# A change to a kernel

A Trainium2 kernel in raw Bass. Each change is traced through the code before it is run; then its result is given, and at the end why.

## The inputs

From the reference program:

~~~python
kernel_name = 'mk_adaln_d2_jaxref_r4_621a87'
~~~

The reference program's inputs, by name, type and shape:

~~~text
L0_attn_x: float32 [4, 1024, 256]
L0_attn_W_in: float32 [256, 1024]
L0_attn_conv_w: float32 [512, 4]
L0_attn_conv_b: float32 [512]
L0_attn_W_x: float32 [512, 33]
L0_attn_dt_w: float32 [512]
L0_attn_dt_b: float32 [512]
L0_attn_A_log: float32 [512, 16]
L0_attn_D: float32 [512]
L0_attn_W_out: float32 [512, 256]
L0_ffn_Wr: float32 [256, 8]
L0_ffn_W1: float32 [8, 256, 384]
L0_ffn_W2: float32 [8, 384, 256]
L0_ffn_W3: float32 [8, 256, 384]
L0_c: float32 [4, 256]
L0_wmod: float32 [256, 1536]
L1_attn_Wqkv: float32 [3072, 256]
L1_attn_Wo: float32 [256, 1024]
L1_ffn_gate_w: float32 [16, 256]
L1_ffn_w1: float32 [16, 256, 512]
L1_ffn_w2: float32 [16, 512, 256]
L1_c: float32 [4, 256]
L1_wmod: float32 [256, 1536]
~~~

## The kernel

This version passes the check below. Parts that the changes do not touch are left out, as marked.

~~~python
from contextlib import ExitStack
import numpy as np
import concourse.bass as bass
from concourse import mybir
ALU = mybir.AluOpType
ACT = mybir.ActivationFunctionType
F32 = mybir.dt.float32
U32, I32 = mybir.dt.uint32, mybir.dt.int32
AX_X = mybir.AxisListType.X
P = 128
B, T, E = 4, 1024, 256
TILES = B * T // P
TPB = T // P
KE = E // P
# ... lines 15 to 17 left out
CH = 512
CPB = T // CH
CT = CH // P
# ... lines 21 to 28 left out
HEADS, DH = 8, 128
# ... lines 30 to 57 left out
def phase_prepare(nc, d, sh):
    with ExitStack() as ctx:
        sb = lambda name, shape: ctx.enter_context(nc.sbuf_tensor(name, shape, F32))
        sem = ctx.enter_context(Semaphores(nc, "prep_"))
# ... lines 62 to 64 left out
        rows = sb("rows", [P, 2, 6, E])
# ... lines 66 to 70 left out
        rows_ready, rows_out, chain = sem("rows_ready"), sem("rows_out"), sem("chain")
# ... lines 72 to 74 left out
        def _(sp):
# ... lines 76 to 91 left out
            sp.dma_start(d["mod_rows"].rearrange("l j b e -> b l j e"), rows[0:B]).then_inc(rows_out, 16)
# ... lines 93 to 95 left out
        def _(pool):
            nc.gpsimd.memset(sh.zeros[:], 0.0)
            nc.gpsimd.memset(sh.ident[:], 0.0).then_inc(ident_set, 1)
# ... lines 99 to 118 left out
        def _(dve):
# ... lines 120 to 138 left out
            dve.sem_inc(rows_ready, 1)
# ... lines 140 to 147 left out
def finish_stats(nc, dve, link, sh, std_ready, rstd_wait):
# ... lines 149 to 153 left out
    link(nc.vector.tensor_tensor(sh.var[:], s[:, :, 2], s[:, :, 5], ALU.add))
    link(nc.vector.tensor_scalar(sh.dif[:], sh.dif[:], 0.25, EPS_LN, ALU.mult, ALU.add))
    nc.vector.scalar_tensor_tensor(out=sh.var[:], in0=sh.var[:], scalar=1.0 / E, in1=sh.dif[:],
                                   op0=ALU.mult, op1=ALU.add).then_inc(std_ready, 1)
    dve.wait_ge(rstd_wait, 1)
    link(nc.vector.reciprocal(sh.rstd[:], sh.var[:]))
def load_mods(sp, d, sh, layer, part, mods_in):
    sp.dma_start(sh.mods[:], d["mod_rows"][layer, 3 * part:3 * part + 3].partition_broadcast(P)).then_inc(mods_in, 16)
# ... lines 162 to 181 stand in the diff
        half_ready, row_ready, turn_done, turn_copied = sem("half_ready"), sem("row_ready"), sem("turn_done"), sem("turn_copied")
        stored = [sem(f"stored{i}") for i in range(CPB)]
        block = ctx.enter_context(nc.Block())
        @block.sync
        def _(sp):
            load_mods(sp, d, sh, layer, 0, mods_in)
            with sp.Fori(0, B) as b:
                for th in range(CPB):
                    sp.wait_ge(turn_copied, b * TPB + (th + 1) * CT + 4)
                    sp.dma_start(d["h_turned"][bass.ds(b * CPB + th, 1)].rearrange("o p k t -> (o p) k t"),
                                 h_chunk[:, th]).then_inc(stored[th], 16)
            for th in range(CPB):
                sp.wait_ge(stored[th], 16 * B + 1)
        @block.scalar
        def _(act):
            act.wait_ge(var_ready, 1)
            nc.scalar.activation(sh.var[:], sh.var[:], ACT.Sqrt).then_inc(std_ready, 1)
            with act.Fori(0, B) as b:
# ... lines 200 to 226 stand in the diff
        ps = lambda name, shape: ctx.enter_context(nc.psum_tensor(name, shape, F32))
        sem = ctx.enter_context(Semaphores(nc, "ss_"))
        x_main = sb("x_main", [P, 2, DC - 1 + CH])
        tail = sb("tail", [P, MD, DC - 1])
        x_conv = sb("x_conv", [P, 2, MD, CH])
        gate = sb("gate", [P, 2, MD, CH])
        delta = sb("delta", [P, 2, MD, CH])
# ... lines 234 to 252 left out
        S = {n: sem(n) for n in names}
        bc_loaded = [sem(f"bc_loaded{i}") for i in range(RING_B)]
        h_loaded = [sem("h_loaded0"), sem("h_loaded1")]
# ... lines 256 to 266 left out
        def _(sp):
            def store_rows(c):
                sp.wait_ge(S["bc_copied"], c + 1)
                sp.dma_start(d["bc_rows"][bass.ds(c, 1)].rearrange("o n t -> (o n) t"), bc_sb[0:2 * NS, :]).then_inc(S["bc_stored"], 16)
# ... lines 271 to 279 left out
            def load_h(c, b, p, first):
                if not first:
                    sp.wait_ge(S["proj_done"], c * 8 - 8)
                sp.dma_start(h_in[:, p], d["h_turned"][bass.ds(c, 1)].rearrange("o p k t -> (o p) k t")).then_inc(h_loaded[p], 16)
            def fill(c, g):
                rows, n, tiles = (d["slots0"], g, 3) if g < FILL0 // 3 else (d["slots1"], g - FILL0 // 3, 2)
                first_row = c * ((FILL0 if g < FILL0 // 3 else FILL1) * P) + n * tiles * P
                part = rows[bass.ds(first_row, tiles * P), :].rearrange("(a p) e -> p a e", p=P)
                sp.dma_start(part, zeros_over(tiles)).then_inc(S["filled"], 16)
# ... lines 289 to 299 left out
            for rows in (d["slots1"][FILL1 * P * B * CPB:], d["outs1"][EXPERTS1 * CAP1:]):
                sp.dma_start(rows.rearrange("(a p) e -> p a e", p=P), zeros_over(rows.shape[0] // P)).then_inc(S["filled"], 16)
# ... lines 302 to 475 left out
        def _(dve):
            def convolve(c, p, m, fresh):
# ... lines 478 to 492 left out
                nc.vector.tensor_copy(tail[:, m, :], xm[:, CH:]).then_inc(S["tail_kept"], 1)
            def finish_delta(c, p):
                dve.wait_ge(S["soft_ready"], c + 1)
                nc.vector.tensor_tensor(delta[:, p], delta[:, p], u[:, p], ALU.add).then_inc(S["delta_ready"], 1)
# ... lines 497 to 507 left out
            def outputs(c, b, th, s):
                g, m = s // MD, s % MD
                dve.wait_ge(S["scanned"], c * STEPS + s + 1)
                if th == 0:
                    nc.vector.tensor_copy(state[:, s, :], da[:, s % RING_A, :, CH - 1]).then_inc(S["states_kept"], 1)
# ... lines 513 to 516 left out
            def take_y(c, p, m):
                dve.wait_ge(S["summed"], (c + 1) * STEPS - MD + m + 1)
                nc.vector.scalar_tensor_tensor(out=u[:, p, m, :], in0=x_conv[:, p, m, :], scalar=sh.vecs[:, 3, m:m + 1],
                                               in1=y_ps[m][:], op0=ALU.mult, op1=ALU.add).then_inc(S["y_taken"], 1)
            def add_out(c, b, th, j):
                tile = c * CT + j
                dve.wait_ge(S["out_done"], c * CT + j + 1)
                nc.vector.tensor_tensor(gated[:, j % 2, :], out_ps[j % 2][:], sh.mods[:, 2, b, :], ALU.mult).then_inc(S["out_added"], 1)
                dve.wait_ge(S["out_added"], c * CT + j + 1)
                nc.vector.tensor_tensor(sh.x[:, tile, :], sh.x[:, tile, :], gated[:, j % 2, :], ALU.add).then_inc(S["out_chain"], 1)
                dve.wait_ge(S["out_chain"], c * CT + j + 1)
# ... lines 528 to 544 left out
            finish_delta(0, 0)
            chunks(dve, body)
            for m in range(MD):
                take_y(B * CPB - 1, 1, m)
            for j in range(CT):
# ... lines 550 to 564 stand in the diff
        rank = sb("rank", [P, TILES, NE])
        mask = sb("mask", [P, 2, TILES, NE])
        both = sb("both", [P, TILES, NE])
        iota_e = sb("iota_e", [P, TILES, NE])
        top = sb("top", [P, 2, TILES])
        idx = sb("idx", [P, TILES])
# ... lines 571 to 574 left out
        before = sb("before", [P, NE, TILES])
# ... lines 576 to 578 left out
        ends = sb("ends", [P, NE])
        offs = sb("offs", [P, NE])
        slot = sb("slot", [P, 2, TILES])
        valid = sb("valid", [P, 2, TILES])
        spare = sb("spare", [P, 1])
# ... lines 584 to 602 stand in the diff
                        sp.dma_start(sh.w13[:, e, i], d[name][e].rearrange("(k p) f -> p k f", p=P)).then_inc(sh.e0_w_in, 16)
                    sp.dma_start(sh.w2_0[:, e], d["L0_ffn_W2"][e].rearrange("(m p) f -> p m f", p=P)).then_inc(sh.e0_w_in, 16)
        @block.gpsimd
        def _(pool):
            nc.gpsimd.memset(tri[:], 1.0).then_inc(pool_chain, 1)
            nc.gpsimd.memset(ones[:], 1.0).then_inc(pool_chain, 1)
            pool.wait_ge(pool_chain, 2)
            nc.gpsimd.affine_select(out=tri[:], in_=tri[:], compare_op=ALU.is_gt, fill=0.0, base=0, pattern=[[1, P]],
                                    channel_multiplier=-1).then_inc(consts_ready, 1)
            nc.gpsimd.iota(iota_e[:], pattern=[[0, TILES], [1, NE]], base=0, channel_multiplier=0,
                           allow_small_or_imprecise_dtypes=True).then_inc(consts_ready, 1)
            nc.gpsimd.memset(run_on[:], 1.0).then_inc(pool_chain, 1)
            pool.wait_ge(pool_chain, 3)
            nc.gpsimd.memset(run_on[:, :, 0:1], 0.0).then_inc(consts_ready, 1)
            nc.gpsimd.iota(offs[:], pattern=[[CAP1, NE]], base=0, channel_multiplier=0,
                           allow_small_or_imprecise_dtypes=True).then_inc(consts_ready, 1)
            nc.gpsimd.iota(spare[:], pattern=[[0, 1]], base=EXPERTS1 * CAP1, channel_multiplier=1,
                           allow_small_or_imprecise_dtypes=True).then_inc(consts_ready, 1)
# ... lines 621 to 627 stand in the diff
                                                 in_=h_rows[:, i, :], in_offset=None).then_inc(scattered, 16)
            pool.wait_ge(scattered, 2 * TILES * 16)
        @block.scalar
        def _(act):
            act.wait_ge(var_ready, 1)
# ... lines 633 to 644 stand in the diff
                nc.scalar.activation(logits[:], logits[:], ACT.Sigmoid).then_inc(score_ready, 1)
            else:
                act.sem_inc(score_ready, 1)
                act.wait_ge(gap_ready, 1)
                nc.scalar.activation(sh.weight[:, 1], sh.weight[:, 1], ACT.Exp).then_inc(exp_ready, 1)
# ... lines 650 to 680 stand in the diff
            nc.tensor.matmul(tot_ps[:], ones[:], both[:], start=True, stop=True).then_inc(ranked, 1)
        @block.vector
        def _(dve):
# ... lines 684 to 699 stand in the diff
            values = logits
            for k in range(2):
                link(nc.vector.tensor_reduce(top[:, k], values[:], AX_X, ALU.max))
                link(nc.vector.tensor_tensor(cand[:], values[:], over(top[:, k]), ALU.is_lt))
                link(nc.vector.scalar_tensor_tensor(out=cand[:], in0=cand[:], scalar=float(NE), in1=iota_e[:], op0=ALU.mult, op1=ALU.add))
                link(nc.vector.tensor_reduce(idx[:], cand[:], AX_X, ALU.min))
                link(nc.vector.tensor_tensor(mask[:, k], iota_e[:], over(idx[:]), ALU.is_equal))
                if k == 0:
                    link(nc.vector.scalar_tensor_tensor(out=scores[:], in0=mask[:, 0], scalar=-3e38, in1=values[:], op0=ALU.mult, op1=ALU.add))
                    values = scores
            nc.vector.tensor_tensor(both[:], mask[:, 0], mask[:, 1], ALU.add).then_inc(masks_ready, 1)
            if layer == 0:
                nc.vector.tensor_tensor(sh.weight[:, 1], top[:, 1], top[:, 0], ALU.subtract).then_inc(gap_ready, 1)
            dve.wait_ge(ranked, 2)
# ... lines 714 to 742 left out
            if layer == 0:
                dve.wait_ge(exp_ready, 1)
# ... lines 745 to 754 left out
def phase_experts0(nc, d, sh):
    U = 4
    with ExitStack() as ctx:
        sb = lambda name, shape: ctx.enter_context(nc.sbuf_tensor(f"e0_{name}", shape, F32))
        ps = lambda name, shape: ctx.enter_context(nc.psum_tensor(f"e0_{name}", shape, F32))
        sem = ctx.enter_context(Semaphores(nc, "e0_"))
# ... lines 761 to 765 left out
        pt = sb("pt", [P, 2, MH0, P])
# ... lines 767 to 772 left out
        x_in, y_out = [sem(f"x_in{i}") for i in range(U)], [sem(f"y_out{i}") for i in range(U)]
# ... lines 774 to 905 left out
def phase_experts1(nc, d, sh):
    S1 = CAP1 // P
    HALF = CAP1 // 2
    with ExitStack() as ctx:
        sb = lambda name, shape: ctx.enter_context(nc.sbuf_tensor(f"e1_{name}", shape, F32))
        ps = lambda name, shape: ctx.enter_context(nc.psum_tensor(f"e1_{name}", shape, F32))
        sem = ctx.enter_context(Semaphores(nc, "e1_"))
# ... lines 913 to 957 left out
        def _(pe):
# ... lines 959 to 966 left out
            def hidden(e, r, q):
                pe.wait_ge(x_copied, (e + 1) * S1)
                pe.wait_ge(w1_in[r], q * 16 + 16)
                for n in range(NH):
                    m, part = n // 2, n % 2
# ... lines 972 to 995 left out
        def _(act):
            def body(e, r, q):
                for n in range(NH):
                    m, part = n // 2, n % 2
# ... lines 1000 to 1002 left out
                    nc.scalar.activation(hid[:, m, part * HALF:(part + 1) * HALF], h_ps[n % 4][:], ACT.Gelu).then_inc(h_act, 1)
# ... lines 1004 to 1022 left out
def phase_combine(nc, d, sh, layer, outs_name):
    R = 4
    with ExitStack() as ctx:
        sb = lambda name, shape: ctx.enter_context(nc.sbuf_tensor(f"cb{layer}_{name}", shape, F32))
        sem = ctx.enter_context(Semaphores(nc, f"cb{layer}_"))
        y = sb("y", [P, R, 2, E])
        tmp = sb("tmp", [P, 2, E])
        gathered = [sem(f"gathered{r}") for r in range(R)]
        x_ready, chain = sem("x_ready"), sem("chain")
        out_stored = sem("out_stored")
# ... lines 1033 to 1043 left out
        def _(dve):
            with dve.Fori(0, B) as b:
                for j in range(TPB):
                    tile, r, t = b * TPB + j, j % R, tmp[:, j % 2, :]
                    dve.wait_ge(gathered[r], b * (32 * TPB // R) + 32 * (j // R + 1))
                    nc.vector.tensor_scalar(t, y[:, r, 0, :], sh.weight[:, 0, bass.ds(tile, 1)], None, ALU.mult).then_inc(chain, 1)
                    dve.wait_ge(chain, tile * 3 + 1)
                    nc.vector.scalar_tensor_tensor(out=t, in0=y[:, r, 1, :], scalar=sh.weight[:, 1, bass.ds(tile, 1)], in1=t,
                                                   op0=ALU.mult, op1=ALU.add).then_inc(chain, 1)
                    dve.wait_ge(chain, tile * 3 + 2)
                    nc.vector.tensor_tensor(t, t, sh.mods[:, 2, b, :], ALU.mult).then_inc(chain, 1)
                    dve.wait_ge(chain, tile * 3 + 3)
                    nc.vector.tensor_tensor(sh.x[:, tile, :], sh.x[:, tile, :], t, ALU.add).then_inc(x_ready, 1)
# ... lines 1057 to 1062 left out
                out = token_tiles(d["out"])
                for b in range(B):
                    sp.wait_ge(x_ready, (b + 1) * TPB)
                    sp.dma_start(out[:, b * TPB:(b + 1) * TPB], sh.x[:, b * TPB:(b + 1) * TPB]).then_inc(out_stored, 16)
                sp.wait_ge(out_stored, 16 * B)
def phase_attention(nc, d, sh):
# ... lines 1069 to 1076 stand in the diff
        sem = ctx.enter_context(Semaphores(nc, "at_"))
        w_qkv = sh.w_qkv
        w_o = sb("w_o", [P, HEADS, E])
        pos = sb("pos", [P, T])
# ... lines 1081 to 1090 stand in the diff
        attn = sb("attn", [P, HEADS, T])
        small = sb("small", [P, 4, 4])
        gated = sb("gated", [P, 2, E])
        s_ps = [ps(f"s_ps{i}", [P, T]) for i in range(2)]
        pt_ps = [ps(f"pt_ps{i}", [P, CT, P]) for i in range(2)]
        o_ps = ps("o_ps", [P, P])
# ... lines 1097 to 1109 stand in the diff
            body(B - 1, True)
        @block.sync
        def _(sp):
            load_mods(sp, d, sh, 1, 0, S["mods_in"])
            sp.dma_start(gate0[:], d["mod_rows"][0, 5].partition_broadcast(P)).then_inc(S["mods_in"], 16)
            sp.dma_start(pos[:], d["posT"]).then_inc(S["pos_in"], 16)
            sp.dma_start(w_o[:], d["woT"].rearrange("(h p) e -> p h e", p=P)).then_inc(S["w_o_in"], 16)
        @block.gpsimd
        def _(pool):
# ... lines 1119 to 1126 left out
                fetch(i)
            nc.gpsimd.memset(hidden_pos[:], 0.0).then_inc(S["later_set"], 1)
            pool.wait_ge(S["later_set"], 1)
            nc.gpsimd.affine_select(out=hidden_pos[:], in_=hidden_pos[:], compare_op=ALU.is_ge, fill=-3e38, base=0,
                                    pattern=[[-1, P]], channel_multiplier=1).then_inc(S["later_set"], 1)
            for i in range(TPB, TILES):
# ... lines 1133 to 1173 stand in the diff
                        end = min((i + 1) * P, (part + 1) * CH)
                        last = nc.tensor.matmul(s_ps[n % 2][:, part * CH:end], qk[:, h % 2, 0, i * P:(i + 1) * P],
                                                qk[:, h % 2, 1, part * CH:end], start=True, stop=True)
                    last.then_inc(S["scored"], 1)
                def turn(n):
                    i = n % TPB
                    pe.wait_ge(S["normed"], b * N + n + 1)
                    for half in range(i // CT + 1):
                        pe.wait_ge(S[f"copied{half}"], (b * N + n + 1) if half == 0 else (b * (N // 2) + n // TPB * CT + i - CT + 1))
                        for j in range(half * CT, min(i + 1, (half + 1) * CT)):
                            last = nc.tensor.transpose(pt_ps[half][:, j % CT, :], probs[:, n % 3, j * P:(j + 1) * P], sh.ident[:])
                        last.then_inc(S[f"turned{half}"], 1)
                def weigh(n):
                    h, i = n // TPB, n % TPB
                    pe.wait_ge(S["copied0"], b * N + n + 2)
# ... lines 1189 to 1196 stand in the diff
                        pe.wait_ge(S["out_added"], b * TPB + t - 2)
                    for h in range(HEADS):
                        last = nc.tensor.matmul(bank(t)[:, 0:E], attn[:, h, t * P:(t + 1) * P], w_o[:, h, :],
                                                start=(h == 0), stop=(h == HEADS - 1))
# ... lines 1201 to 1211 stand in the diff
                    if n < N and n % TPB in PROJECT and n // TPB + 1 < HEADS:
                        project(n // TPB + 1, PROJECT.index(n % TPB))
                    if 2 <= n < N + 2:
                        turn(n - 2)
                    if not last_batch and TURN <= n < TURN + TPB:
                        turn_rows(b + 1, n - TURN)
                    if n >= 3:
                        weigh(n - 3)
                pe.wait_ge(S["attn_ready"], b * N + N + 1)
                for t in range(TPB):
                    output(t)
            batches(pe, batch)
        @block.scalar
        def _(act):
            def root(nb):
                act.wait_ge(S["var_ready"], nb + 1)
# ... lines 1228 to 1236 stand in the diff
            for j in range(TPB):
                copy_rows(0, j)
            def batch(b, last_batch):
                def exponential(n):
                    i = n % TPB
                    act.wait_ge(S["bias_ready"], b * N + n + 1)
                    if n >= 3:
                        act.wait_ge(S[f"turned{(n - 3) % TPB // CT}"],
                                    (b * N + n - 2) if (n - 3) % TPB < CT else (b * (N // 2) + (n - 3) // TPB * CT + (n - 3) % TPB - CT + 1))
                    nc.scalar.activation(probs[:, n % 3, 0:(i + 1) * P], s_ps[n % 2][:, 0:(i + 1) * P], ACT.Exp,
                                         bias=small[:, n % 4, 1:2], scale=SCALE, accum_out=small[:, n % 4, 2:3]).then_inc(S["exp_done"], 1)
                def copy_turned(n):
                    i = n % TPB
                    for half in range(i // CT + 1):
                        m = min(i + 1, (half + 1) * CT) - half * CT
                        act.wait_ge(S[f"turned{half}"], (b * N + n + 1) if half == 0 else (b * (N // 2) + n // TPB * CT + i - CT + 1))
# ... lines 1253 to 1262 stand in the diff
                    if not last_batch and COPY <= n < COPY + TPB:
                        copy_rows(b + 1, n - COPY)
                    if n < N:
                        exponential(n)
                    if not last_batch and n == ROOT:
                        root(b + 1)
            batches(act, batch)
        @block.vector
        def _(dve):
            STATS_OPS = 6
            def combine(nb, j):
                tile, r, t = nb * TPB + j, j % R, tmp[:, j % 2, :]
                dve.wait_ge(gathered[r], nb * (32 * TPB // R) + 32 * (j // R + 1))
                nc.vector.tensor_scalar(t, y[:, r, 0, :], sh.weight[:, 0, bass.ds(tile, 1)], None, ALU.mult).then_inc(S["combine_chain"], 1)
                dve.wait_ge(S["combine_chain"], tile * 3 + 1)
                nc.vector.scalar_tensor_tensor(out=t, in0=y[:, r, 1, :], scalar=sh.weight[:, 1, bass.ds(tile, 1)], in1=t,
                                               op0=ALU.mult, op1=ALU.add).then_inc(S["combine_chain"], 1)
                dve.wait_ge(S["combine_chain"], tile * 3 + 2)
                nc.vector.tensor_tensor(t, t, gate0[:, nb, :], ALU.mult).then_inc(S["combine_chain"], 1)
                dve.wait_ge(S["combine_chain"], tile * 3 + 3)
                nc.vector.tensor_tensor(sh.x[:, tile, :], sh.x[:, tile, :], t, ALU.add).then_inc(S["combined"], 1)
                dve.wait_ge(S["combined"], tile + 1)
                nc.vector.bn_stats(sh.stats[:, tile, :], sh.x[:, tile, :]).then_inc(S["stats_in"], 1)
            def variance(nb):
                at = bass.ds(nb * TPB, TPB)
                stat = lambda i: sh.stats[:, at, i]
                mean, dif, var = sh.mean[:, at], sh.dif[:, at], sh.var[:, at]
                count = [0]
                def link(ins):
                    count[0] += 1
                    ins.then_inc(S["stats_chain"], 1)
                    dve.wait_ge(S["stats_chain"], nb * STATS_OPS + count[0])
                dve.wait_ge(S["stats_in"], nb * TPB + TPB)
# ... lines 1296 to 1301 left out
                nc.vector.scalar_tensor_tensor(out=var, in0=var, scalar=1.0 / E, in1=dif, op0=ALU.mult, op1=ALU.add).then_inc(S["var_ready"], 1)
            def invert(nb):
                at = bass.ds(nb * TPB, TPB)
                dve.wait_ge(S["std_ready"], nb + 1)
                nc.vector.reciprocal(sh.rstd[:, at], sh.var[:, at]).then_inc(S["rstd_ready"], 1)
            def normalise_rows(nb, j):
                tile = nb * TPB + j
# ... lines 1309 to 1318 stand in the diff
                combine(0, j)
            variance(0)
            invert(0)
            for j in range(TPB):
                normalise_rows(0, j)
# ... lines 1324 to 1335 stand in the diff
                    dve.wait_ge(S["scored"], b * N + n + 1)
                    nc.vector.tensor_tensor(diagonal, diagonal, hidden_pos[:], ALU.add).then_inc(S["masked"], 1)
                    dve.wait_ge(S["masked"], b * N + n + 1)
                    nc.vector.reduce_max(small[:, n % 4, 0:1], s_ps[n % 2][:, 0:(i + 1) * P], AX_X).then_inc(S["max_taken"], 1)
                    dve.wait_ge(S["max_taken"], b * N + n + 1)
                    nc.vector.tensor_scalar(small[:, n % 4, 1:2], small[:, n % 4, 0:1], -SCALE, None, ALU.mult).then_inc(S["bias_ready"], 1)
                def normalise(n):
                    i = n % TPB
                    dve.wait_ge(S["exp_done"], b * N + n + 1)
                    nc.vector.reciprocal(small[:, n % 4, 3:4], small[:, n % 4, 2:3]).then_inc(S["inverted"], 1)
                    dve.wait_ge(S["inverted"], b * N + n + 1)
                    row = probs[:, n % 3, 0:(i + 1) * P]
                    nc.vector.tensor_scalar(row, row, small[:, n % 4, 3:4], None, ALU.mult).then_inc(S["normed"], 1)
                def keep(n):
# ... lines 1350 to 1357 stand in the diff
                    if not last_batch:
                        if n in ADD:
                            combine(b + 1, ADD.index(n))
                        if n == VAR:
                            variance(b + 1)
                        if n == INVERT:
                            invert(b + 1)
                        if NORM <= n < NORM + TPB:
                            normalise_rows(b + 1, n - NORM)
                    if n < N:
                        maximum(n)
# ... lines 1369 to 1375 stand in the diff
                    nc.vector.tensor_tensor(gated[:, t % 2, :], bank(t)[:, 0:E], sh.mods[:, 2, b, :], ALU.mult).then_inc(S["out_added"], 1)
                    dve.wait_ge(S["out_added"], tile + 2)
                    nc.vector.tensor_tensor(sh.x[:, tile, :], sh.x[:, tile, :], gated[:, t % 2, :], ALU.add).then_inc(S["chain"], 1)
                    dve.wait_ge(S["chain"], tile + 1)
                    nc.vector.bn_stats(sh.stats[:, tile, :], sh.x[:, tile, :])
# ... lines 1381 to 1402 left out
    sh = Shared()
    with ExitStack() as ctx:
        sb = lambda name, shape, dt=F32: ctx.enter_context(nc.sbuf_tensor(name, shape, dt))
        sh.x = sb("x", [P, TILES, E])
        sh.mods = sb("mods", [P, 3, B, E])
        sh.ident = sb("ident", [P, P])
        sh.zeros = sb("zeros", [P, E])
        sh.stats = sb("stats", [P, TILES, 6])
        sh.mean, sh.var, sh.rstd, sh.dif = (sb(name, [P, TILES]) for name in ("mean", "var", "rstd", "dif"))
        sh.slot_of = sb("slot_of", [P, 2, TILES], U32)
        sh.weight = sb("weight", [P, 2, TILES])
        sh.owner_i = sb("owner_i", [P, TILES0], I32)
# ... lines 1415 to 1489 left out
~~~

## The check

Each version is built for the chip and then run in the instruction-level simulator with its race detector on. The run must end, and the outputs must be finite and agree with the reference within bounds. A version can fail by a data race, a semaphore race, a deadlock, NaN or inf, wrong values, a read of memory that it has not written, or a refusal by the build. The simulator fills memory that was never written with NaN and refuses most reads of bytes that still belong to an earlier tile.

## Change 1, to the kernel above

~~~diff
--- before.py
+++ after.py
@@ -162,20 +162,28 @@
 def norm_rows(nc, dve, sh, half, rows, half_ready, row_ready, rows_freed):
     ring = rows.shape[1]
     with dve.Fori(0, B) as b:
-        for j in range(TPB):
+        def first_half(j):
             tile = b * TPB + j
-            nc.vector.scalar_tensor_tensor(out=half[:, j % 2, :], in0=sh.x[:, tile, :], scalar=sh.mean[:, bass.ds(tile, 1)],
+            dve.wait_ge(row_ready, tile + 1)
+            nc.vector.scalar_tensor_tensor(out=half[:, j % 4, :], in0=sh.x[:, tile, :], scalar=sh.mean[:, bass.ds(tile, 1)],
                                            in1=sh.mods[:, 1, b, :], op0=ALU.subtract, op1=ALU.mult).then_inc(half_ready, 1)
+        def second_half(j):
+            tile = b * TPB + j
             dve.wait_ge(half_ready, b * TPB + j + 1)
-            dve.wait_ge(rows_freed, b * TPB + j + 1)
-            nc.vector.scalar_tensor_tensor(out=rows[:, j % ring, :], in0=half[:, j % 2, :], scalar=sh.rstd[:, bass.ds(tile, 1)],
+            rows_freed(b, j)
+            nc.vector.scalar_tensor_tensor(out=rows[:, j % ring, :], in0=half[:, j % 4, :], scalar=sh.rstd[:, bass.ds(tile, 1)],
                                            in1=sh.mods[:, 0, b, :], op0=ALU.mult, op1=ALU.add).then_inc(row_ready, 1)
+        first_half(0)
+        for j in range(1, TPB):
+            first_half(j)
+            second_half(j - 1)
+        second_half(TPB - 1)
 def phase_norm_turn(nc, d, sh, layer):
     with ExitStack() as ctx:
         sb = lambda name, shape: ctx.enter_context(nc.sbuf_tensor(f"nt{layer}_{name}", shape, F32))
         sem = ctx.enter_context(Semaphores(nc, f"nt{layer}_"))
-        half = sb("half", [P, 2, E])
-        h_row = sb("h_row", [P, 2, E])
+        half = sb("half", [P, 4, E])
+        h_row = sb("h_row", [P, 4, E])
         h_chunk = sb("h_chunk", [P, CPB, KE, CH])
         turned = [ctx.enter_context(nc.psum_tensor(f"nt{layer}_turned{i}", [P, KE, P], F32)) for i in range(4)]
         mods_in, var_ready, std_ready, chain = sem("mods_in"), sem("var_ready"), sem("std_ready"), sem("chain")
@@ -200,27 +208,28 @@
                 for j in range(TPB):
                     if j % CT == 0:
                         act.wait_ge(stored[j // CT], b * 16 + 1)
-                    act.wait_ge(turn_done, b * TPB + j + 3)
+                    act.wait_ge(turn_done, b * TPB + j + 5)
                     nc.scalar.copy(h_chunk[:, j // CT, :, (j % CT) * P:(j % CT + 1) * P], turned[j % 4][:]).then_inc(turn_copied, 1)
         @block.tensor
         def _(pe):
-            pe.sem_inc(turn_done, 2)
+            pe.sem_inc(turn_done, 4)
             pe.sem_inc(turn_copied, 4)
+            pe.sem_inc(row_ready, 4)
             for th in range(CPB):
                 pe.sem_inc(stored[th], 1)
             with pe.Fori(0, B) as b:
                 for j in range(TPB):
-                    pe.wait_ge(row_ready, b * TPB + j + 1)
+                    pe.wait_ge(row_ready, b * TPB + j + 5)
                     pe.wait_ge(turn_copied, b * TPB + j + 1)
                     for k in range(KE):
-                        last = nc.tensor.transpose(turned[j % 4][:, k, :], h_row[:, j % 2, k * P:(k + 1) * P], sh.ident[:])
+                        last = nc.tensor.transpose(turned[j % 4][:, k, :], h_row[:, j % 4, k * P:(k + 1) * P], sh.ident[:])
                     last.then_inc(turn_done, 1)
         @block.vector
         def _(dve):
             link = link_on(dve, chain)
             finish_stats(nc, dve, link, sh, var_ready, std_ready)
             dve.wait_ge(mods_in, 16)
-            norm_rows(nc, dve, sh, half, h_row, half_ready, row_ready, turn_done)
+            norm_rows(nc, dve, sh, half, h_row, half_ready, row_ready, lambda b, j: dve.wait_ge(turn_done, b * TPB + j + 1))
 def phase_mamba(nc, d, sh):
     with ExitStack() as ctx:
         sb = lambda name, shape: ctx.enter_context(nc.sbuf_tensor(name, shape, F32))
@@ -550,15 +559,16 @@
                 add_out(B * CPB - 1, B - 1, 1, j)
 def phase_route(nc, d, sh, layer, gate_name, slots_name):
     NE = (EXPERTS0, EXPERTS1)[layer]
+    RT = 4
     with ExitStack() as ctx:
         sb = lambda name, shape, dt=F32: ctx.enter_context(nc.sbuf_tensor(f"rt{layer}_{name}", shape, dt))
         ps = lambda name, shape: ctx.enter_context(nc.psum_tensor(f"rt{layer}_{name}", shape, F32))
         sem = ctx.enter_context(Semaphores(nc, f"rt{layer}_"))
         gate_w = sb("gate_w", [P, KE, NE])
-        half = sb("half", [P, 2, E])
+        half = sb("half", [P, 4, E])
         row8 = sb("row8", [P, TPB, E])
         h_rows = sb("h_rows", [P, TILES, E])
-        h_tr = sb("h_tr", [P, 2, KE, P])
+        h_tr = sb("h_tr", [P, RT, KE, P])
         logits = sb("logits", [P, TILES, NE])
         scores = sb("scores", [P, TILES, NE])
         cand = sb("cand", [P, TILES, NE])
@@ -584,19 +594,24 @@
         wsum = sb("wsum", [P, TILES])
         tiles_at = sb("tiles_at", [P, TILES0])
         owner = sb("owner", [P, TILES0])
-        turned = [ps(f"turned{i}", [P, KE, P]) for i in range(2)]
+        turned = [ps(f"turned{i}", [P, KE, P]) for i in range(RT)]
         logit_ps = ps("logit_ps", [P, TPB, NE])
         tri_ps, tot_ps = ps("tri_ps", [P, TILES, NE]), ps("tot_ps", [P, TILES, NE])
-        (mods_in, gate_in, var_ready, std_ready, chain, half_ready, row_ready, row_turned, turn_copied, logits_done, rows_copied,
+        (mods_in, gate_in, var_ready, std_ready, chain, half_ready, row_ready, row_turned, turn_copied, logits_done,
          logits_copied, consts_ready, score_ready, masks_ready, ranked, gap_ready, exp_ready, slots_ready, scattered, pool_chain) = (
             sem(n) for n in ("mods_in gate_in var_ready std_ready chain half_ready row_ready row_turned turn_copied logits_done "
-                             "rows_copied logits_copied consts_ready score_ready masks_ready ranked gap_ready exp_ready "
+                             "logits_copied consts_ready score_ready masks_ready ranked gap_ready exp_ready "
                              "slots_ready scattered pool_chain").split())
+        rows_copied = [sem(f"rows_copied{th}") for th in range(CPB)]
         block = ctx.enter_context(nc.Block())
         @block.sync
         def _(sp):
             load_mods(sp, d, sh, layer, 1, mods_in)
             sp.dma_start(gate_w[:], d[gate_name].rearrange("(k p) n -> p k n", p=P)).then_inc(gate_in, 16)
+            with sp.Fori(0, B) as b:
+                for th in range(CPB):
+                    sp.wait_ge(row_ready, b * TPB + (th + 1) * CT + 4)
+                    sp.dma_start(h_rows[:, bass.ds(b * TPB + th * CT, CT), :], row8[:, th * CT:(th + 1) * CT, :]).then_inc(rows_copied[th], 16)
             if layer == 0:
                 for e in range(EXPERTS0):
                     for i, name in enumerate(("L0_ffn_W1", "L0_ffn_W3")):
@@ -621,7 +636,8 @@
             nc.gpsimd.iota(tiles_at[:], pattern=[[P, TILES0]], base=0, channel_multiplier=0,
                            allow_small_or_imprecise_dtypes=True).then_inc(consts_ready, 1)
             pool.wait_ge(slots_ready, 1)
-            pool.wait_ge(rows_copied, TILES + 1)
+            for th in range(CPB):
+                pool.wait_ge(rows_copied[th], 16 * B + 1)
             for i in range(TILES):
                 for k in range(2):
                     nc.gpsimd.indirect_dma_start(out=d[slots_name], out_offset=bass.IndirectOffsetOnAxis(ap=sh.slot_of[:, k, i:i + 1], axis=0),
@@ -633,12 +649,10 @@
             nc.scalar.activation(sh.var[:], sh.var[:], ACT.Sqrt).then_inc(std_ready, 1)
             with act.Fori(0, B) as b:
                 for j in range(TPB):
-                    act.wait_ge(row_ready, b * TPB + j + 1)
-                    nc.scalar.copy(h_rows[:, b * TPB + j, :], row8[:, j, :]).then_inc(rows_copied, 1)
                     act.wait_ge(row_turned, b * TPB + j + 1 + TPB)
                     act.wait_ge(logits_done, b * TPB + j + 1)
-                    nc.scalar.copy(h_tr[:, j % 2], turned[j % 2][:]).then_inc(turn_copied, 1)
-                act.wait_ge(logits_done, b * TPB + TPB + 2)
+                    nc.scalar.copy(h_tr[:, j % RT], turned[j % RT][:]).then_inc(turn_copied, 1)
+                act.wait_ge(logits_done, b * TPB + TPB + RT)
                 nc.scalar.copy(logits[:, bass.ds(b * TPB, TPB), :], logit_ps[:]).then_inc(logits_copied, 1)
             act.wait_ge(logits_copied, B + 1)
             if layer == 1:
@@ -650,31 +664,33 @@
         @block.tensor
         def _(pe):
             pe.sem_inc(row_turned, TPB)
-            pe.sem_inc(logits_done, 2)
-            pe.sem_inc(turn_copied, 2)
+            pe.sem_inc(logits_done, RT)
+            pe.sem_inc(turn_copied, RT)
+            pe.sem_inc(row_ready, 4)
             pe.sem_inc(logits_copied, 1)
-            pe.sem_inc(rows_copied, 1)
+            for th in range(CPB):
+                pe.sem_inc(rows_copied[th], 1)
             pe.wait_ge(gate_in, 16)
             with pe.Fori(0, B) as b:
                 def turn(j):
-                    pe.wait_ge(row_ready, b * TPB + j + 1)
+                    pe.wait_ge(row_ready, b * TPB + j + 5)
                     pe.wait_ge(turn_copied, b * TPB + j + 1)
                     for k in range(KE):
-                        last = nc.tensor.transpose(turned[j % 2][:, k, :], row8[:, j, k * P:(k + 1) * P], sh.ident[:])
+                        last = nc.tensor.transpose(turned[j % RT][:, k, :], row8[:, j, k * P:(k + 1) * P], sh.ident[:])
                     last.then_inc(row_turned, 1)
                 def product(j):
-                    pe.wait_ge(turn_copied, b * TPB + j + 3)
+                    pe.wait_ge(turn_copied, b * TPB + j + RT + 1)
                     if j == 0:
                         pe.wait_ge(logits_copied, b + 1)
                     for k in range(KE):
-                        last = nc.tensor.matmul(logit_ps[:, j, :], h_tr[:, j % 2, k, :], gate_w[:, k, :],
+                        last = nc.tensor.matmul(logit_ps[:, j, :], h_tr[:, j % RT, k, :], gate_w[:, k, :],
                                                 start=(k == 0), stop=(k == KE - 1))
                     last.then_inc(logits_done, 1)
-                turn(0)
-                for j in range(1, TPB):
-                    turn(j)
-                    product(j - 1)
-                product(TPB - 1)
+                for j in range(TPB + 2):
+                    if j < TPB:
+                        turn(j)
+                    if j >= 2:
+                        product(j - 2)
             pe.wait_ge(masks_ready, 1)
             pe.wait_ge(consts_ready, 1)
             nc.tensor.matmul(tri_ps[:], tri[:], both[:], start=True, stop=True).then_inc(ranked, 1)
@@ -684,16 +700,11 @@
             link = link_on(dve, chain)
             finish_stats(nc, dve, link, sh, var_ready, std_ready)
             dve.wait_ge(mods_in, 16)
-            with dve.Fori(0, B) as b:
-                for j in range(TPB):
-                    tile = b * TPB + j
-                    nc.vector.scalar_tensor_tensor(out=half[:, j % 2, :], in0=sh.x[:, tile, :], scalar=sh.mean[:, bass.ds(tile, 1)],
-                                                   in1=sh.mods[:, 1, b, :], op0=ALU.subtract, op1=ALU.mult).then_inc(half_ready, 1)
-                    dve.wait_ge(half_ready, b * TPB + j + 1)
-                    dve.wait_ge(row_turned, b * TPB + j + 1)
-                    dve.wait_ge(rows_copied, b * TPB + 1)
-                    nc.vector.scalar_tensor_tensor(out=row8[:, j, :], in0=half[:, j % 2, :], scalar=sh.rstd[:, bass.ds(tile, 1)],
-                                                   in1=sh.mods[:, 0, b, :], op0=ALU.mult, op1=ALU.add).then_inc(row_ready, 1)
+            def row_free(b, j):
+                dve.wait_ge(row_turned, b * TPB + j + 1)
+                if j % CT == 0:
+                    dve.wait_ge(rows_copied[j // CT], b * 16 + 1)
+            norm_rows(nc, dve, sh, half, row8, half_ready, row_ready, row_free)
             over = lambda a: a.rearrange("p (t o) -> p t o", o=1).broadcast_to([P, TILES, NE])
             dve.wait_ge(score_ready, 1)
             dve.wait_ge(consts_ready, 6)
@@ -1069,8 +1080,8 @@
     R = 2
     SCALE = float(1.0 / np.sqrt(np.float32(DH)))
     N = HEADS * TPB
-    PROJECT = (1, 3, 5, 7)
-    QK = 2 * CPB
+    PROJECT = (1, 2, 3, 5, 6, 7)
+    PIECES = 3 * CPB
     with ExitStack() as ctx:
         sb = lambda name, shape: ctx.enter_context(nc.sbuf_tensor(f"at_{name}", shape, F32))
         ps = lambda name, shape: ctx.enter_context(nc.psum_tensor(f"at_{name}", shape, F32))
@@ -1081,10 +1092,10 @@
         gate0 = sb("gate0", [P, B, E])
         y = sb("y", [P, R, 2, E])
         tmp = sb("tmp", [P, 2, E])
-        rows = sb("rows", [P, 2, E])
+        rows = sb("rows", [P, 4, E])
         hidden_pos = sb("later", [P, P])
         h_b = sb("h_b", [P, CPB, KE, CH])
-        v = sb("v", [P, TPB, HEADS, DH])
+        v = sb("v", [P, 2, TPB, DH])
         qk = sb("qk", [P, 2, 2, T])
         probs = sb("probs", [P, 3, T])
         pt = sb("pt", [P, 2, TPB, P])
@@ -1097,13 +1108,13 @@
         qk_ps = ps("qk_ps", [P, CH])
         gathered = [sem(f"gathered{r}") for r in range(R)]
         names = ("mods_in pos_in w_o_in combine_chain combined stats_in stats_chain var_ready std_ready rstd_ready half_ready row_ready row_turned "
-                 "h_copied later_set v_done v_copied qk_done qk_ready scored masked max_taken bias_ready exp_done inverted "
+                 "h_copied later_set qk_done qk_ready scored masked max_taken bias_ready exp_done inverted "
                  "normed turned0 turned1 copied0 copied1 pv_done attn_ready out_done out_added chain").split()
         S = {n: sem(n) for n in names}
         block = ctx.enter_context(nc.Block())
         ADD = tuple(4 + 5 * j for j in range(TPB))
         VAR, ROOT, INVERT = ADD[-1] + 2, ADD[-1] + 4, ADD[-1] + 6
-        NORM, TURN, COPY = N - 10, N - 8, N - 7
+        NORM, TURN, COPY = N - 11, N - 8, N - 7
         def batches(eng, body):
             with eng.Fori(0, B - 1) as b:
                 body(b, False)
@@ -1133,41 +1144,45 @@
                 fetch(i)
         def bank(n):
             return s_ps[n // 2 % 2][:, (n % 2) * CH:(n % 2 + 1) * CH]
+        def piece_bank(h, i):
+            return qk_ps[:] if h else bank(i)
         @block.tensor
         def _(pe):
             for name in ("qk_done", "qk_ready", "out_added", "pv_done", "attn_ready", "copied0", "copied1", "h_copied"):
                 pe.sem_inc(S[name], 1)
-            pe.sem_inc(S["row_turned"], 2)
+            pe.sem_inc(S["row_turned"], 4)
             pe.wait_ge(sh.att_w_in, 16)
             pe.wait_ge(S["w_o_in"], 16)
             def turn_rows(nb, j):
                 pe.wait_ge(S["row_ready"], nb * TPB + j + 1)
                 pe.wait_ge(S["h_copied"], nb * TPB + j + 1)
                 if j == 0:
-                    pe.wait_ge(S["qk_ready"], nb * (HEADS * QK) + 1)
+                    pe.wait_ge(S["qk_ready"], nb * (HEADS * PIECES) + 1)
                 for k in range(KE):
-                    last = nc.tensor.transpose(qk_ps[:, k * P:(k + 1) * P], rows[:, j % 2, k * P:(k + 1) * P], sh.ident[:])
+                    last = nc.tensor.transpose(qk_ps[:, k * P:(k + 1) * P], rows[:, j % 4, k * P:(k + 1) * P], sh.ident[:])
                 last.then_inc(S["row_turned"], 1)
             for j in range(TPB):
                 turn_rows(0, j)
             def batch(b, last_batch):
-                def values(n):
-                    t, part = n // 2, n % 2
-                    if n >= 4:
-                        pe.wait_ge(S["v_copied"], b * 16 + n - 3)
-                    for k in range(KE):
-                        last = nc.tensor.matmul(bank(n), h_b[:, t // CT, k, (t % CT) * P:(t % CT + 1) * P],
-                                                w_qkv[:, k, part * 4:part * 4 + 4, 2, :], start=(k == 0), stop=(k == KE - 1))
-                    last.then_inc(S["v_done"], 1)
                 def project(h, i):
-                    pe.wait_ge(S["qk_ready"], b * (HEADS * QK) + h * QK + i + 1)
-                    for k in range(KE):
-                        last = nc.tensor.matmul(qk_ps[:], w_qkv[:, k, h, i // 2, :], h_b[:, i % 2, k, :], start=(k == 0), stop=(k == KE - 1))
+                    out = piece_bank(h, i)
+                    if h > 0:
+                        pe.wait_ge(S["qk_ready"], b * (HEADS * PIECES) + h * PIECES + i + 1)
+                    elif i >= 4:
+                        pe.wait_ge(S["qk_ready"], b * (HEADS * PIECES) + i - 2)
+                    if i < 4:
+                        for k in range(KE):
+                            last = nc.tensor.matmul(out, w_qkv[:, k, h, i // 2, :], h_b[:, i % 2, k, :], start=(k == 0), stop=(k == KE - 1))
+                    else:
+                        for t in range(CT):
+                            at = slice(t * P, (t + 1) * P)
+                            for k in range(KE):
+                                last = nc.tensor.matmul(out[:, at], h_b[:, i % 2, k, at], w_qkv[:, k, h, 2, :], start=(k == 0), stop=(k == KE - 1))
                     last.then_inc(S["qk_done"], 1)
                 def score(n):
                     h, i = n // TPB, n % TPB
                     if i == 0:
-                        pe.wait_ge(S["qk_ready"], b * (HEADS * QK) + (h + 1) * QK + 1)
+                        pe.wait_ge(S["qk_ready"], b * (HEADS * PIECES) + h * PIECES + (4 if h else PIECES) + 1)
                     if n >= 2:
                         pe.wait_ge(S["exp_done"], b * N + n - 1)
                     for part in range(i // CT + 1):
@@ -1189,8 +1204,10 @@
                     if i >= CT:
                         pe.wait_ge(S["copied1"], b * (N // 2) + h * CT + i - CT + 2)
                     pe.wait_ge(S["attn_ready"], b * N + n + 1)
+                    if i == 0:
+                        pe.wait_ge(S["qk_ready"], b * (HEADS * PIECES) + (h + 1) * PIECES + 1)
                     for j in range(i + 1):
-                        last = nc.tensor.matmul(o_ps[:], v[:, j, h, :], pt[:, n % 2, j, :], start=(j == 0), stop=(j == i))
+                        last = nc.tensor.matmul(o_ps[:], v[:, h % 2, j, :], pt[:, n % 2, j, :], start=(j == 0), stop=(j == i))
                     last.then_inc(S["pv_done"], 1)
                 def output(t):
                     if t >= 4:
@@ -1201,11 +1218,8 @@
                     last.then_inc(S["out_done"], 1)
                 pe.wait_ge(S["h_copied"], b * TPB + TPB + 1)
                 pe.wait_ge(S["out_added"], b * TPB + 1)
-                for n in range(2 * TPB):
-                    values(n)
-                for i in range(QK):
+                for i in range(PIECES):
                     project(0, i)
-                pe.wait_ge(S["v_copied"], b * 16 + 16)
                 for n in range(N + 3):
                     if n < N:
                         score(n)
@@ -1228,9 +1242,9 @@
                 of_batch = bass.ds(nb * TPB, TPB)
                 nc.scalar.activation(sh.var[:, of_batch], sh.var[:, of_batch], ACT.Sqrt).then_inc(S["std_ready"], 1)
             def copy_rows(nb, j):
-                act.wait_ge(S["row_turned"], nb * TPB + j + 3)
+                act.wait_ge(S["row_turned"], nb * TPB + j + 5)
                 if j == 0:
-                    act.wait_ge(S["qk_done"], nb * (HEADS * QK) + 1)
+                    act.wait_ge(S["qk_done"], nb * (HEADS * PIECES) + 1)
                 nc.scalar.copy(h_b[:, j // CT, :, (j % CT) * P:(j % CT + 1) * P],
                                qk_ps[:, 0:KE * P].rearrange("p (k t) -> p k t", k=KE)).then_inc(S["h_copied"], 1)
             root(0)
@@ -1253,10 +1267,6 @@
                         if n >= 2 and half == 0:
                             act.wait_ge(S["pv_done"], b * N + n)
                         nc.scalar.copy(pt[:, n % 2, half * CT:half * CT + m, :], pt_ps[half][:, 0:m, :]).then_inc(S[f"copied{half}"], 1)
-                act.wait_ge(S["pv_done"], b * N + 1)
-                for n in range(2 * TPB):
-                    act.wait_ge(S["v_done"], b * 16 + n + 1)
-                    nc.scalar.copy(v[:, n // 2, (n % 2) * 4:(n % 2) * 4 + 4, :], bank(n)).then_inc(S["v_copied"], 1)
                 for n in range(N + 2):
                     if n >= 2:
                         copy_turned(n - 2)
@@ -1309,10 +1319,10 @@
                 if j == 0:
                     dve.wait_ge(S["rstd_ready"], nb + 1)
                 dve.wait_ge(S["row_turned"], tile + 1)
-                nc.vector.scalar_tensor_tensor(out=rows[:, j % 2, :], in0=sh.x[:, tile, :], scalar=sh.mean[:, bass.ds(tile, 1)],
+                nc.vector.scalar_tensor_tensor(out=rows[:, j % 4, :], in0=sh.x[:, tile, :], scalar=sh.mean[:, bass.ds(tile, 1)],
                                                in1=sh.mods[:, 1, nb, :], op0=ALU.subtract, op1=ALU.mult).then_inc(S["half_ready"], 1)
                 dve.wait_ge(S["half_ready"], tile + 1)
-                nc.vector.scalar_tensor_tensor(out=rows[:, j % 2, :], in0=rows[:, j % 2, :], scalar=sh.rstd[:, bass.ds(tile, 1)],
+                nc.vector.scalar_tensor_tensor(out=rows[:, j % 4, :], in0=rows[:, j % 4, :], scalar=sh.rstd[:, bass.ds(tile, 1)],
                                                in1=sh.mods[:, 0, nb, :], op0=ALU.mult, op1=ALU.add).then_inc(S["row_ready"], 1)
             dve.wait_ge(S["mods_in"], 32)
             for j in range(TPB):
@@ -1324,12 +1334,17 @@
             dve.wait_ge(S["pos_in"], 16)
             dve.wait_ge(S["later_set"], 2)
             def batch(b, last_batch):
-                def add_pos(h, i):
-                    dve.wait_ge(S["qk_done"], b * (HEADS * QK) + h * QK + i + 2)
+                def take_piece(h, i):
+                    dve.wait_ge(S["qk_done"], b * (HEADS * PIECES) + h * PIECES + i + 2)
                     if i == 0 and h >= 2:
                         dve.wait_ge(S["scored"], b * N + (h - 1) * TPB)
-                    nc.vector.tensor_tensor(qk[:, h % 2, i // 2, (i % 2) * CH:(i % 2 + 1) * CH], qk_ps[:],
-                                            pos[:, (i % 2) * CH:(i % 2 + 1) * CH], ALU.add).then_inc(S["qk_ready"], 1)
+                    if i < 4:
+                        nc.vector.tensor_tensor(qk[:, h % 2, i // 2, (i % 2) * CH:(i % 2 + 1) * CH], piece_bank(h, i),
+                                                pos[:, (i % 2) * CH:(i % 2 + 1) * CH], ALU.add).then_inc(S["qk_ready"], 1)
+                    else:
+                        dve.wait_ge(S["pv_done"], b * N + max(h - 1, 0) * TPB + 1)
+                        nc.vector.tensor_copy(v[:, h % 2, (i % 2) * CT:(i % 2 + 1) * CT, :],
+                                              piece_bank(h, i).rearrange("p (t f) -> p t f", t=CT)).then_inc(S["qk_ready"], 1)
                 def maximum(n):
                     i = n % TPB
                     diagonal = s_ps[n % 2][:, i * P:(i + 1) * P]
@@ -1350,8 +1365,8 @@
                     h, i = n // TPB, n % TPB
                     dve.wait_ge(S["pv_done"], b * N + n + 2)
                     nc.vector.tensor_copy(attn[:, h, i * P:(i + 1) * P], o_ps[:]).then_inc(S["attn_ready"], 1)
-                for i in range(QK):
-                    add_pos(0, i)
+                for i in range(PIECES):
+                    take_piece(0, i)
                 for n in range(N + 4):
                     if n >= 4:
                         keep(n - 4)
@@ -1369,7 +1384,7 @@
                     if 1 <= n <= N:
                         normalise(n - 1)
                     if n < N and n % TPB in PROJECT and n // TPB + 1 < HEADS:
-                        add_pos(n // TPB + 1, PROJECT.index(n % TPB))
+                        take_piece(n // TPB + 1, PROJECT.index(n % TPB))
                 for t in range(TPB):
                     tile = b * TPB + t
                     dve.wait_ge(S["out_done"], tile + 1)
~~~

### Trace

1. Hunks in order.
   - `norm_rows`: split into `first_half`/`second_half`, `half` ring 4, a wait on `row_ready`, and `rows_freed` becomes a callable.
   - `phase_norm_turn`: `half` and `h_row` become 4 deep. `turn_done` is pre-set to 4 and `row_ready` to 4.
   - `phase_route`: `RT = 4` for `turned` and `h_tr`. `row8` to `h_rows` moves from ScalarE to an SP DMA on `rows_copied[th]`. `product` lags `turn` by two. `norm_rows` is reused.
   - `phase_attention`: six pieces per head, `v` as `[P, 2, TPB, DH]`, head 0 staged in `s_ps` banks, `rows` ring 4, `NORM = N - 11`, and ScalarE's `v` copies removed.

2. `norm_rows`, `half` ring. Could `first_half(4)` overwrite `half[:, 0]` before `second_half(0)` has read it? It waits `row_ready >= 5`: 4 from PE and 1 from `second_half(0)`. Tile 0 waits for 1, so it already needs PE's increment. Tile 31 waits for 32 = 4 + 28, that is, `second_half` of tile 27, the last user of slot 3. At the batch edge tile 8 needs 9, tile 4's increment, issued earlier on the same engine. Ordered, without deadlock.
   `half_ready >= tile + 1` is a VectorE count, and `first_half(j)` comes later in a strict FIFO.

3. `phase_norm_turn`. `h_row[:, j % 4]` is rewritten after `turn_done >= tile + 1`; at tile 4 that is 5 = 4 + turn 0. ScalarE waits `tile + 5`, turn `tile` itself. PE waits `row_ready >= tile + 5`, the row itself. `turned[j % 4]` waits `turn_copied >= tile + 1` with 4 preset, so it sees copy `tile - 4`. Both `+ 5` wait constants moved together with the presets.

4. Route, rows out. The SP DMA for `th` waits `row_ready >= b * 8 + (th + 1) * 4 + 4`: at b=0 th=0 that is 8, rows 0 to 3. Rewriting `row8[:, 0]` in b=1 waits `rows_copied[0] >= 17`, which is preset 1 plus a full 16. Rows 1 to 3 follow that wait on the same engine. `row_turned >= tile + 1` with preset 8 covers turn `tile - 8`.
   Can two DMAs on one semaphore mix counts? The next one for `th` needs rows written after the full count of the previous one, so one is in flight at a time. GpSimd waits 65 = 16 * 4 + 1 on both before its indirect DMAs read `h_rows`. The removed ScalarE `row_ready` wait guarded only its removed copy. The weight loads now queue behind the loop, and SP waits on nothing that they feed.

5. Route, PE and ScalarE. `turn(j)` needs copy `tile - 4`. `copy(j)` needs `logits_done >= tile + 1`, that is, product `tile - 4`. `product(j)` needs `turn_copied >= tile + 5`, copy `tile`. PE order is turn 0, 1, 2, product 0, turn 3, product 1, and so on. Turn 4 needs copy 0; copy 4 needs product 0; copy 7 needs product 3, issued after turn 5. No cycle. The last wait, `b * 8 + 12`, is all eight products plus 4.
   PSUM: four `turned`, `logit_ps`, and `tri_ps`/`tot_ps`, which one matmul each fills, so each fits a bank. That makes seven banks. Each product finishes both k before the next `start`, so cleared bits cost nothing.

6. SBUF growth is 4 KiB in norm-turn and 4 KiB in route, while attention shrinks by 22 KiB. The route total cannot be formed, since the sizes of `sh.w13` and others are left out.

7. Attention, head 0. Pieces 0 to 3 go to banks 0 to 3, then 4 and 5 reuse banks 0 and 1. Piece 4 waits `qk_ready >= b * 48 + 2`, preset 1 plus piece 0; piece 5 waits for piece 1. Earlier use of these banks by `output` closes with `out_added >= b * 8 + 1`. `score(0)` waits for all six (`PIECES`), so scores do not overwrite unread pieces.

8. Later heads share `qk_ps`. `project(h, i)` waits for every earlier piece, and `take_piece` waits `qk_done` at +2, its own. `score` with i=0 needs pieces 0 to 3, taken at n % 8 = 1, 2, 3, 5, before the next head. `weigh(8h)` needs all six, the last at n % 8 = 7, and runs three iterations into the head.
   V operands: `h_b[:, i % 2, k, at]` gives 128 tokens and `w_qkv[:, k, h, 2, :]` gives 128 columns. `v[:, h % 2, (i % 2) * 4 ...]` matches the read `v[:, h % 2, j, :]`.

9. `v` ring. Head h overwrites head h-2 after `pv_done >= b * 64 + (h - 1) * 8 + 1`: for h=2 that is 9, preset 1 plus weigh 0 to 7. For h=0 and 1 it is the whole previous batch. For h=7 the value is 49, weigh(47) at PE n=50, while `take_piece(7, 4)` runs at n=54. The `qk` ring at h=2 waits `scored >= 8`, head 0.

10. Removed ScalarE wait `pv_done >= b * N + 1`. `copy_turned(0)` and `(1)` have no `pv_done` wait; could they overwrite `pt` while weigh(62) or (63) of the previous batch reads it? They wait `turned0`. Turn 0 waits `normed` from VectorE, which ran `keep(63)` under `pv_done >= b * N + 65` in that previous batch. The chain PE, VectorE, PE, ScalarE orders the access. The removed `v_done` and `v_copied` have no printed user left.

11. Next batch's rows. `turn_rows(b+1, 0)` at n=56 waits `qk_ready >= (b+1) * 48 + 1`; the last piece is taken at VectorE n=55. `copy_rows` waits for 48 more `qk_done` before overwriting `h_b`, which now covers V too. The `rows` ring: row 4 at VectorE n=57 waits for turn 0 at PE n=56, which needs `normed(54)` from n=55. Row 5 at n=58 waits for PE n=57, which needs `copy_rows(0)` at ScalarE n=57, after `copy_turned(55)`, fed by PE n=57's earlier `turn(55)` and VectorE n=56. No cycle. `INVERT` is 45, before `NORM` 53.

12. No fault was found. The riskiest access is ScalarE's `pt` write at a batch start, closed transitively by `keep`'s `pv_done` wait. What remains open is the unseen SBUF total in route. The forecast is a pass.

Verdict before the run: it passes the check (chance of passing: 86 in 100).

### Result

The version passed the check.

## Why change 1 passed

A near version failed with a data race:

~~~text
RaceCondition: Single-core race (core 0)
WRITE(nt0_half) without proper synchronization with prior op READ(nt0_half) which is DVE instruction #80, but this WRITE is only synchronized with DVE instructions through #78.
[cut]
~~~

From that version to this one (the hunks that bear on the fault; 8 others are left out):

~~~diff
--- before.py
+++ after.py
@@ -165,5 +165,6 @@
         def first_half(j):
             tile = b * TPB + j
-            nc.vector.scalar_tensor_tensor(out=half[:, j % 2, :], in0=sh.x[:, tile, :], scalar=sh.mean[:, bass.ds(tile, 1)],
+            dve.wait_ge(row_ready, tile + 1)
+            nc.vector.scalar_tensor_tensor(out=half[:, j % 4, :], in0=sh.x[:, tile, :], scalar=sh.mean[:, bass.ds(tile, 1)],
                                            in1=sh.mods[:, 1, b, :], op0=ALU.subtract, op1=ALU.mult).then_inc(half_ready, 1)
         def second_half(j):
@@ -171,5 +172,5 @@
             dve.wait_ge(half_ready, b * TPB + j + 1)
             rows_freed(b, j)
-            nc.vector.scalar_tensor_tensor(out=rows[:, j % ring, :], in0=half[:, j % 2, :], scalar=sh.rstd[:, bass.ds(tile, 1)],
+            nc.vector.scalar_tensor_tensor(out=rows[:, j % ring, :], in0=half[:, j % 4, :], scalar=sh.rstd[:, bass.ds(tile, 1)],
                                            in1=sh.mods[:, 0, b, :], op0=ALU.mult, op1=ALU.add).then_inc(row_ready, 1)
         first_half(0)
@@ -182,5 +183,5 @@
         sb = lambda name, shape: ctx.enter_context(nc.sbuf_tensor(f"nt{layer}_{name}", shape, F32))
         sem = ctx.enter_context(Semaphores(nc, f"nt{layer}_"))
-        half = sb("half", [P, 2, E])
+        half = sb("half", [P, 4, E])
         h_row = sb("h_row", [P, 4, E])
         h_chunk = sb("h_chunk", [P, CPB, KE, CH])
@@ -214,9 +215,10 @@
             pe.sem_inc(turn_done, 4)
             pe.sem_inc(turn_copied, 4)
+            pe.sem_inc(row_ready, 4)
             for th in range(CPB):
                 pe.sem_inc(stored[th], 1)
             with pe.Fori(0, B) as b:
                 for j in range(TPB):
-                    pe.wait_ge(row_ready, b * TPB + j + 1)
+                    pe.wait_ge(row_ready, b * TPB + j + 5)
                     pe.wait_ge(turn_copied, b * TPB + j + 1)
                     for k in range(KE):
~~~

The pass turns on `norm_rows`. The reordering issues `first_half(j)` before `second_half(j - 1)`, so `half` must outlive more instructions.

In the near version, with `half[:, j % 2, :]`, the order is first 0, first 1, second 0, first 2. First 2 rewrites slot 0, which second 0 reads immediately before it. The latest wait on VectorE's own work, `dve.wait_ge(half_ready, b * TPB + j + 1)` for j = 0, covers only first 0; the `rows_freed` wait after it is met by the preset of `turn_done`. The message names `nt0_half`: likely #78 is first 0 and #80 is second 0. The rule, from the message: a write must be synchronised with the prior read, and here VectorE's own issue order did not suffice.

Here `half[:, j % 4, :]` moves the first reuse to first 4. Its `dve.wait_ge(row_ready, tile + 1)` needs 5, and `pe.sem_inc(row_ready, 4)` supplies only 4, so second 0 must have completed. The wait and the four slots match; with two slots, first 2 would need 3, which the preset alone meets. The preset shifts PE's wait to `j + 5`.

With four slots, the `half_ready` wait of second 2 also covers first 2, issued after second 0. Whether four slots without the `row_ready` wait would pass was not run.

On a chip. No chip run of this version is shown, and a pass in the simulator leaves that open.

The trace in hindsight. The forecast was right. No step that the verdict rests on is false, but the last sentence of step 2 has the order wrong as worded: `first_half(j)` is issued before the `half_ready` wait of `second_half(j)`, not after it. Step 2 decided it: it asked whether `first_half(4)` could overwrite `half[:, 0]` before `second_half(0)` had read it and closed that with 5 = 4 + 1, the hazard of the near version's message. Step 12 named another access, the `pt` write, as riskiest; its chain through `keep` (`pv_done` at b * 64 + 65) recounts correctly.

The pass settles the open doubt of steps 6 and 12: the route phase's space, whose total rested on left-out sizes, fits. Step 5's seven-bank count took matmul outputs as one bank each; the pass shows that the allocation builds, not the exact layout.

To carry over. When two dependent steps on one engine are software-pipelined through a ring, recount the ring depth against the new order and check that some completed wait before each reuse covers the last reader, with semaphore presets subtracted.
